# A change to a kernel

A Trainium2 kernel in raw Bass. Each change is traced through the code before it is run; then its result is given, and at the end why.

## The inputs

From the reference program:

~~~python
kernel_name = 'mk_hybrid_d1_jaxref_r4_8af4b9'
~~~

The reference program's inputs, by name, type and shape:

~~~text
L0_attn_a_x: float32 [16, 512, 256]
L0_attn_a_w_qkv: float32 [768, 256]
L0_attn_a_w_out: float32 [256, 256]
L0_attn_a_b_out: float32 [256]
L0_attn_b_Wk: float32 [256, 256]
L0_attn_b_bk: float32 [256]
L0_attn_b_gk: float32 [256]
L0_attn_b_betak: float32 [256]
L0_attn_b_Wq: float32 [256, 256]
L0_attn_b_bq: float32 [256]
L0_attn_b_gq: float32 [256]
L0_attn_b_betaq: float32 [256]
L0_attn_b_Wv: float32 [256, 256]
L0_attn_b_bv: float32 [256]
L0_attn_b_gv: float32 [256]
L0_attn_b_betav: float32 [256]
L0_ffn_router_w: float32 [256, 8]
L0_ffn_w1: float32 [256, 1024]
L0_ffn_b1: float32 [1024]
L0_ffn_w2: float32 [1024, 256]
L0_ffn_b2: float32 [256]
~~~

## The kernel

This version passes the check below. Parts that the changes do not touch are left out, as marked.

~~~python
from contextlib import ExitStack
import concourse.bass as bass
from concourse import mybir
F32 = mybir.dt.float32
F32R = mybir.dt.float32r
BF16 = mybir.dt.bfloat16
ALU = mybir.AluOpType
ACT = mybir.ActivationFunctionType
X_AXIS = mybir.AxisListType.X
P = 128
PARTS = ("hi", "lo")
class Turn:
# ... lines 13 to 24 left out
def at(turn, per_turn, k):
    if isinstance(turn, Turn):
        count = turn.offset * per_turn + k
        value = turn.multiples[turn.scale * per_turn]
        return value + count if count else value
    return turn * per_turn + k
def tiles_of(half):
    return range(4) if half is None else range(2 * half, 2 * half + 2)
def hybrid_block(nc, x, w_qkv, w_out, b_out, w_kqv, b_kqv, kq_gain, v_gain, v_beta,
                 router_w, w1, b1, w2, b2, out):
    NB, N, D = x.shape
# ... lines 36 to 43 left out
    with ExitStack() as ctx:
        def sb(name, shape, dt=F32, cx=ctx):
            return cx.enter_context(nc.sbuf_tensor(name, shape, dt))
        def split(name, shape):
            return [sb(f"{name}_{part}", shape, F32R) for part in PARTS]
        def sem(name):
            return ctx.enter_context(nc.semaphore(name))
# ... lines 51 to 72 left out
        mvA, mvF, mvK = sb("mvA", [P, T, 2]), sb("mvF", [P, T, 2]), sb("mvK", [P, T, 3, 2])
        rsA, rsF, rsK = sb("rsA", [P, T]), sb("rsF", [P, T]), sb("rsK", [P, T, 3])
# ... lines 75 to 85 left out
        xn_a = sb("xn_a", [P, T, D])
        xn_b = sb("xn_b", [P, T, D])
        xT_s = split("xT", [P, C, N])
# ... lines 89 to 108 left out
        x1 = sb("x1", [P, T, D])
        x1T_s = split("x1T", [P, C, N])
        x2 = sb("x2", [P, T, D])
        kqT_s = split("kqT", [P, 2 * C, N])
        x3 = sb("x3", [P, T, D])
        x3T_s = split("x3T", [P, C, N])
# ... lines 115 to 117 left out
        X = ctx.enter_context(nc.psum_tensor("X", [P, 2, 512], F32))
        Y = ctx.enter_context(nc.psum_tensor("Y", [P, 2, 512], F32))
        O = ctx.enter_context(nc.psum_tensor("O", [P, 2, 512], F32))
# ... lines 121 to 123 left out
        a_stats a_mv a_ve a_rstd a_xn a_xnT a_xT_hi a_xT_lo
        a_q a_q_exp a_q_relu a_q_f a_q_hi a_q_lo
        a_kv a_kv_exp a_kv_relu a_k_f a_k_hi a_k_lo a_v_hi a_v_lo
        a_km a_km_part a_km_f a_km_hi a_km_lo a_att a_den a_den_eps a_z a_attn a_attn_hi a_attn_lo
        a_res a_out a_x1 a1_stats a1_mv a1_ve a1_rstd a1_xn a1_xnT a1_xT_hi a1_xT_lo
        f_router f_logits_T f_router_turn f_logit_hi f_logits f_top f_shift f_exp f_psum f_prec f_p2 f_tsum f_trec f_comb_p f_comb f_b2 f_res
        f_h f_h_hi f_gelu f_h_lo f_o f_y f_y_tile
        half_out half_sum half_stats half_mv half_ve half_rstd half_xn half_xnT half_xT_hi half_xT_lo
        b_stats b_mv b_ve b_rstd b_xn b_res b_xnT b_xT_hi b_xT_lo
        b_kqv b_kqv_stats b_kqv_mv b_kqv_ve b_kqv_rstd b_kqv_n b_v_g b_v_f b_v_hi b_v_lo
        b_kq_n b_kT b_kT_f b_kT_hi b_kT_lo b_qT b_qT_f0 b_qT_f1 b_qT_hi b_qT_lo
        b_sc b_max b_prob b_pT b_pT_hi b_pT_lo b_rec b_out b_x3
        b3_stats b3_mv b3_ve b3_rstd b3_xn b3_xnT b3_xT_hi b3_xT_lo""".split()
        S = {n: sem(n) for n in names}
        A1_FIRST, B_FIRST, B3_LAST, F_LAST = range(4)
        def step(name, kind, b, half, place):
            return (S[f"half_{kind}"], place + 1) if half == 0 else (S[name], at(b, 1, 1))
        def norm_step(pre, kind, b, half, place):
            return step(f"{pre}_{kind}", kind, b, half, place)
        W_QKV, W_OUT, W_R, W_1, W_2, W_KQV = range(6)
        w_in = [sem(f"w_in{n}") for n in range(6)]
        places, base = [], 0
        for src, dst in ((w_qkv, wqkv_s), (w_out, wout_s),
                         (router_w, [wr_s[:, :, 0:E], wr_s[:, :, E:2 * E]]), (w1, w1_s), (w2, w2_s), (w_kqv, wkqv_s)):
            chunks, width = src.shape[0] // P, src.shape[1]
            view = stage[:, base:base + chunks * width].rearrange("p (c n) -> p c n", c=chunks)
            places.append((src, dst, view))
            base += chunks * width
        NWT = len(places)
        WARM = (20, 12, 6, 24, 16, 6, 16)
        NCONST = 10
        block = ctx.enter_context(nc.Block())
        @block.sync
        def _(sp):
            def load_x(b, peeled=False):
                if not (peeled and b == 0):
                    sp.wait_ge(S["a_x1"], at(b, 1, 0))
                sp.dma_start(x_in[:], x[bass.ds(b, 1)].rearrange("o (t p) d -> p (o t) d", p=P)) \
                    .then_inc(S["x_in"], 16)
            def store_out(b):
                sp.wait_ge(S["f_y"], 2 * b + 3)
                sp.dma_start(out[bass.ds(b, 1)].rearrange("o (t p) d -> p (o t) d", p=P), xn_b[:]) \
                    .then_inc(S["x_out"], 16)
            load_x(0, True)
            for n, (src, dst, view) in enumerate(places):
                sp.dma_start(view, src.rearrange("(c p) n -> p c n", p=P)).then_inc(w_in[n], 16)
                if n == W_OUT:
                    sp.dma_start(bias_f[:], b_kqv).then_inc(S["bias_in"], 16)
            sp.dma_start(kq_gain_sb[:], kq_gain).then_inc(S["small_in"], 16)
            sp.dma_start(b1_sb[:], b1).then_inc(S["small_in"], 16)
            sp.dma_start(bout_sb[:], b_out.partition_broadcast(P)).then_inc(S["small_in"], 16)
            sp.dma_start(b2_sb[:], b2.partition_broadcast(P)).then_inc(S["small_in"], 16)
            sp.dma_start(v_gain_sb[:], v_gain.partition_broadcast(P)).then_inc(S["small_in"], 16)
            sp.dma_start(v_beta_sb[:], v_beta.partition_broadcast(P)).then_inc(S["x_out"], 16)
            sp.wait_ge(S["bias_part"], 5)
            sp.wait_ge(S["zeroed"], 1)
            for row in range(3):
                sp.dma_start(bkqv_rows[row:row + 1, :], bias_b[0:1, row, :]).then_inc(S["bias_rows"], 16)
            load_x(1)
            load_x(2)
            with sp.Fori(1, NB - 2) as i:
                load_x(i + 2)
                store_out(i - 1)
            store_out(NB - 3)
            store_out(NB - 2)
            for t in range(T):
                sp.wait_ge(S["f_y_tile"], t + 1)
                sp.dma_start(out[NB - 1, t * P:(t + 1) * P, :], xn_b[:, t, :]).then_inc(S["x_out"], 16)
            sp.wait_ge(S["x_out"], 16 * (NB + T))
        @block.tensor
        def _(pe):
            def mm3(dst, l_hi, l_lo, r_hi, r_lo, start, stop):
                pe.matmul(dst, l_hi, r_hi, start=start, stop=False, skip_group_check=True)
                pe.matmul(dst, l_hi, r_lo, start=False, stop=False, skip_group_check=True)
                return pe.matmul(dst, l_lo, r_hi, start=False, stop=stop, skip_group_check=True)
# ... lines 199 to 201 left out
            def turn(dst, src, done):
                for c in range(C):
                    for t in range(T):
                        op = pe.transpose(dst[:, c, t * P:(t + 1) * P], src[:, t, c * P:(c + 1) * P], ident[:])
                op.then_inc(done, 1)
            def turn_half(pre, dst, src, b, half, place):
                pe.wait_ge(*norm_step(pre, "xn", b, half, place))
                for t in tiles_of(half):
                    for c in range(C):
                        op = pe.transpose(dst[:, c, t * P:(t + 1) * P], src[:, t, c * P:(c + 1) * P], ident[:])
                op.then_inc(norm_step(pre, "xnT", b, half, place)[0], 1)
            def a_turn(b, prev):
# ... lines 214 to 216 left out
                elif b != 0:
                    pe.wait_ge(S["a1_xT_lo"], at(b, 1, 0))
                turn(X, xn_a, S["a_xnT"])
            def a_q(b, prev):
# ... lines 221 to 223 left out
                for passes in (HI_MOVING, LO_MOVING):
                    if passes is LO_MOVING:
                        pe.wait_ge(S["a_xT_lo"], at(b, 1, 1))
                    for m in range(C):
                        for k in range(C):
                            for w, x in passes:
                                op = pe.matmul(Y[:, m, :], wqkv_s[w][:, k, m * P:(m + 1) * P], xT_s[x][:, k, :],
                                               start=(k == 0 and passes is HI_MOVING and w == HI),
                                               stop=(k == C - 1 and passes is LO_MOVING), skip_group_check=True)
                op.then_inc(S["a_q"], 1)
            def a_kv(b, pair):
                dst = (X, Y)[pair]
                if pair:
                    pe.wait_ge(S["a_q_relu"], at(b, 1, 1))
                for t in range(2):
                    tok = slice((2 * pair + t) * P, (2 * pair + t + 1) * P)
                    for k in range(C):
                        op = mm3(dst[:, t, :], xT_s[0][:, k, tok], xT_s[1][:, k, tok],
# ... lines 242 to 252 left out
                                       stop=(t == T - 1), skip_group_check=True)
                op.then_inc(S["a_km"], 1)
            def a_att(b, prev):
                pe.wait_ge(S["a_km_hi"], at(b, 1, 1))
                pe.wait_ge(S["a_q_lo"], at(b, 1, 1))
                if prev:
                    pe.wait_ge(S["b3_xT_lo"], at(b - 1, 1, 0))
                for dst, first, done in ((Y, C, "a_den"), (X, 0, "a_att")):
                    for passes in (HI_STATIONARY, LO_STATIONARY):
                        if dst is Y and passes is LO_STATIONARY:
                            pe.wait_ge(S["a_km_lo"], at(b, 1, 1))
                        for c in range(C):
                            for m, q in passes:
                                op = pe.matmul(dst[:, c, :], km_s[m][:, first + c, :], qT_s[q][:, c, :],
                                               start=(m == HI and q == HI), stop=(m == LO), skip_group_check=True)
                            if passes is LO_STATIONARY:
                                op.then_inc(S[done], 1)
            def a_out(b, halves=False):
                for passes, ready in ((HI_STATIONARY, "a_attn_hi"), (LO_STATIONARY, "a_attn_lo")):
                    for c in range(C):
                        pe.wait_ge(S[ready], at(b, C, c + 1))
                        if c == 0 and passes is HI_STATIONARY:
                            pe.wait_ge(S["a_attn"], at(b, C, C))
                        for t in range(T):
                            for a, w in passes:
                                op = pe.matmul(X[:, t // 2, (t % 2) * D:(t % 2 + 1) * D],
                                               xT_s[a][:, c, t * P:(t + 1) * P], wout_s[w][:, c, :],
                                               start=(c == 0 and a == HI and w == HI and t % 2 == 0),
                                               stop=(c == C - 1 and a == LO), skip_group_check=True)
# ... lines 282 to 290 stand in the diff
                for c in range(C):
                    for part in range(2):
                        op = pe.matmul(O[:, 0, :], wr_s[:, c, :], xs[part][:, c, :], start=(c == 0 and part == 0),
                                       stop=(c == C - 1 and part == 1))
                op.then_inc(S["f_router"], 1)
            def f_router_turn(r):
                pe.wait_ge(S["f_logits_T"], at(r, 1, 1))
                for t in range(T):
                    op = pe.transpose(O[:, 1, t * P:(t + 1) * P], logits_T[:, t * P:(t + 1) * P], ident[:])
                op.then_inc(S["f_router_turn"], 1)
            def f_h(r, f, xs):
                if not (r is 0 and f < 2):
                    pe.wait_ge(S["f_gelu"], at(r, NF, f - 1))
                ch = slice(f * P, (f + 1) * P)
                for k in range(C):
                    op = mm3(H[f % 2][:], w1_s[0][:, k, ch], w1_s[1][:, k, ch], xs[0][:, k, :], xs[1][:, k, :],
                             k == 0, k == C - 1)
                op.then_inc(S["f_h"], 1)
            def f_o(r, f, halves=False):
                pe.wait_ge(S["f_h_hi"], at(r, NF, f + 1))
                if f == 0:
                    pe.wait_ge(S["f_logits"], at(r, 1, 1))
                for passes in (HI_STATIONARY, LO_STATIONARY):
                    if passes is LO_STATIONARY:
                        pe.wait_ge(S["f_h_lo"], at(r, NF, f + 1))
                    for t in range(T):
                        for h, w in passes:
                            op = pe.matmul(O[:, t // 2, (t % 2) * D:(t % 2 + 1) * D],
                                           h_s[f % HR][h][:, t * P:(t + 1) * P], w2_s[w][:, f, :],
                                           start=(f == 0 and h == HI and w == HI and t % 2 == 0),
                                           stop=(f == NF - 1 and h == LO), skip_group_check=True)
                        if halves and passes is LO_STATIONARY and t == 1:
                            op.then_inc(S["half_out"], 1)
                op.then_inc(S["f_o"], 1)
            def b_turn(b):
                pe.wait_ge(S["b_xn"], at(b, 1, 1))
                turn(Y, xn_b, S["b_xnT"])
            def b_kqv(b, t):
                dst = (Y, X)[t % 2]
                if t == 0:
# ... lines 331 to 337 stand in the diff
                tok = slice(t * P, (t + 1) * P)
                for bank, col, width in ((0, 0, 2 * D), (1, 2 * D, D)):
                    cols = slice(col, col + width)
                    if t >= 2:
                        pe.wait_ge(S[("b_kq_n", "b_kqv_n")[bank]], at(b, T, t - 1))
                    pe.matmul(dst[:, bank, 0:width], ones_b[:], bkqv_rows[:, cols], start=True, stop=False,
                              skip_group_check=True)
                    for k in range(C):
                        op = mm3(dst[:, bank, 0:width], xT_s[0][:, k, tok], xT_s[1][:, k, tok],
                                 wkqv_s[0][:, k, cols], wkqv_s[1][:, k, cols], False, k == C - 1)
                op.then_inc(S["b_kqv"], 1)
            def b_kq_turn(b, which):
                dst, done = ((Y, S["b_kT"]), (X, S["b_qT"]))[which]
                for t in range(T):
                    if which == 0 and t == 0:
                        pe.wait_ge(S["b_kqv_n"], at(b, T, 3))
                    elif which == 0 and t == T - 1:
                        pe.wait_ge(S["b_kq_n"], at(b, T, T))
                    elif which == 1 and t == 0:
                        pe.wait_ge(S["b_kqv_n"], at(b, T, T))
                    for c in range(C):
                        ch = slice((which * C + c) * P, (which * C + c + 1) * P)
                        op = pe.transpose(dst[:, c, t * P:(t + 1) * P], kq_n[:, t, ch], ident[:])
                op.then_inc(done, 1)
            def b_scores(b, pair):
                dst = (Y, X)[pair]
                if pair == 0:
                    pe.wait_ge(S["b_kT_hi"], at(b, C, C))
                    pe.wait_ge(S["b_qT_hi"], at(b, C, C))
                    pe.wait_ge(S["b_kT_f"], at(b, C, C))
                for k, q in ((HI, HI), (LO, HI), (HI, LO)):
                    if pair == 0 and k == LO:
                        pe.wait_ge(S["b_kT_lo"], at(b, 1, 1))
                    if pair == 0 and q == LO:
                        pe.wait_ge(S["b_qT_lo"], at(b, C, C))
                    for t in range(2):
                        for c in range(C):
                            op = pe.matmul(dst[:, t, :], kqT_s[k][:, c, (2 * pair + t) * P:(2 * pair + t + 1) * P],
                                           kqT_s[q][:, C + c, :], start=(k == HI and q == HI and c == 0),
                                           stop=(q == LO and c == C - 1), skip_group_check=True)
                op.then_inc(S["b_sc"], 1)
            def b_prob_turn(b, pair):
                dst = (Y, X)[pair]
# ... lines 381 to 387 left out
            def b_out(b, halves=False):
# ... lines 389 to 391 left out
                for passes in (HI_STATIONARY, LO_STATIONARY):
                    if passes is LO_STATIONARY:
                        pe.wait_ge(S["b_pT_lo"], at(b, 2, 2))
                    for t in range(T):
# ... lines 396 to 401 left out
                        if halves and passes is LO_STATIONARY and t == 1:
                            op.then_inc(S["half_out"], 1)
                op.then_inc(S["b_out"], 1)
            def b3_turn(b):
                pe.wait_ge(S["b3_xn"], at(b, 1, 1))
                turn(X, xn_b, S["b3_xnT"])
            def phase_1(i, has_a, has_prev, r):
                f_h(r, 0, x1T_s)
                f_h(r, 1, x1T_s)
                if has_prev:
                    b_out(i - 1)
                f_router(r, x1T_s)
                f_h(r, 2, x1T_s)
                if has_a:
                    a_turn(i + 1, has_prev)
                f_router_turn(r)
                f_h(r, 3, x1T_s)
                if has_a:
                    a_q(i + 1, has_prev)
                    a_kv(i + 1, 0)
                    a_kv(i + 1, 1)
                f_o(r, 0)
                f_o(r, 1)
                if has_prev:
                    if has_a:
                        pe.wait_ge(S["a_v_lo"], at(i + 1, 2, 1))
                    b3_turn(i - 1)
                f_h(r, 4, x1T_s)
                f_o(r, 2)
                if has_a:
                    a_km(i + 1)
                f_h(r, 5, x1T_s)
                f_o(r, 3)
                if has_a:
                    a_att(i + 1, has_prev)
                f_h(r, 6, x1T_s)
                f_o(r, 4)
                f_h(r, 7, x1T_s)
                f_o(r, 5)
# ... lines 441 to 468 stand in the diff
                    f_o(r, 2)
                    f_h(r, 5, x3T_s)
                b_kqv(i, 2)
                b_kqv(i, 3)
                if has_prev:
# ... lines 474 to 479 stand in the diff
                    f_h(r, 7, x3T_s)
                    f_o(r, 5)
                b_scores(i, 0)
                b_scores(i, 1)
                if has_prev:
                    f_o(r, 6)
                    f_o(r, 7)
                b_prob_turn(i, 0)
                b_prob_turn(i, 1)
            def keep_warm(n):
                for _ in range(n):
                    pe.matmul(H[1][:].rearrange("p (a n) -> p a n", n=P), ones_b[:],
                              ones_b[:].unsqueeze(1).to_broadcast([P, N // P, P]), start=True, stop=True)
            pe.wait_ge(S["pool_const"], 2)
            keep_warm(WARM[0])
            pe.wait_ge(S["pool_const"], 4)
            a_turn(0, False)
            pe.wait_ge(S["w_lo"], W_QKV + 1)
            a_q(0, False)
            a_kv(0, 0)
            a_kv(0, 1)
            pe.wait_ge(S["pool_const"], NCONST)
            keep_warm(WARM[1])
            a_km(0)
            keep_warm(WARM[2])
            a_att(0, False)
            keep_warm(WARM[3])
            pe.wait_ge(S["w_lo"], W_OUT + 1)
            pe.wait_ge(S["bias_rows"], 3 * 16)
            a_out(0, True)
            keep_warm(WARM[4])
            turn_half("a1", X, xn_a, 0, 0, A1_FIRST)
            turn_half("a1", Y, xn_a, 0, 1, A1_FIRST)
            keep_warm(WARM[5])
            pe.wait_ge(S["w_lo"], W_KQV + 1)
# ... lines 515 to 520 stand in the diff
                phase_2(i, True, True, run + 1)
            phase_1(NB - 1, False, True, 2 * NB - 3)
            phase_2(NB - 1, False, True, 2 * NB - 2)
            b_out(NB - 1, True)
            keep_warm(WARM[6])
            turn_half("b3", X, xn_b, NB - 1, 0, B3_LAST)
            turn_half("b3", Y, xn_b, NB - 1, 1, B3_LAST)
            pe.wait_ge(S["b3_xT_lo"], NB)
            r = 2 * NB - 1
            f_router(r, x3T_s)
            f_h(r, 0, x3T_s)
            f_router_turn(r)
            f_h(r, 1, x3T_s)
            for f in range(NF):
                if f + 2 < NF:
                    f_h(r, f + 2, x3T_s)
                f_o(r, f, f == NF - 1)
        def q_exp(b):
            return tmp[:] if b is 0 else x2[:].rearrange("p (c t) d -> p c (t d)", c=C)
        def by_chunk(tiles):
            return tiles.rearrange("p t (c d) -> p t c d", c=C)
        @block.scalar
        def _(act):
            def take_hi(dst, src, ready, value, done):
                act.wait_ge(ready, value)
                act.activation(dst, src, ACT.Copy).then_inc(done, 1)
            def take_hi_half(dst, src, pre, b, half, place):
                tok = slice(half * (N // 2), (half + 1) * (N // 2))
                ready, value = norm_step(pre, "xnT", b, half, place)
                take_hi(dst[:, :, tok], src[:, :, tok], ready, value, norm_step(pre, "xT_hi", b, half, place)[0])
# ... lines 551 to 556 left out
            def a_kv(b, pair):
                src = (X, Y)[pair]
                act.wait_ge(S["a_kv"], at(b, 2, pair + 1))
                if b is 0 and pair == 0:
# ... lines 561 to 568 left out
            def a_den(b):
                if b is 0:
# ... lines 571 to 575 left out
            def a_attn_hi(b, c):
                act.wait_ge(S["a_attn"], at(b, C, c + 1))
                act.activation(xT_s[0][:, c, :], q_f[:, c, :], ACT.Copy).then_inc(S["a_attn_hi"], 1)
            def f_logits_T(r):
                act.wait_ge(S["f_router"], at(r, 1, 1))
                act.activation(logits_T, O[:, 0, :], ACT.Copy).then_inc(S["f_logits_T"], 1)
            def f_gelu(r, f):
                act.wait_ge(S["f_h"], at(r, NF, f + 1))
                if not (r is 0 and f < 2):
                    act.wait_ge(S["f_h_lo"], at(r, NF, f - 1))
                if not (r is 0 and f < HR):
# ... lines 587 to 594 left out
            def b_kq_gain(b, which, c, dst, done):
                g = 2 * C * which + c
                act.wait_ge(S[("b_kT", "b_qT")[which]], at(b, 1, 1))
                act.activation(dst, (Y, X)[which][:, c, :], ACT.Identity, bias=kq_gain_sb[:, g + C:g + C + 1],
# ... lines 599 to 609 left out
            def b_exp(b, t):
                src = (Y, X)[t // 2]
# ... lines 612 to 614 left out
            def phase_1(i, has_a, has_prev, r):
                f_gelu(r, 0)
                f_gelu(r, 1)
                f_logits_T(r)
                f_gelu(r, 2)
                if has_a:
                    take_hi(xT_s[0][:], X[:], S["a_xnT"], at(i + 1, 1, 1), S["a_xT_hi"])
                f_gelu(r, 3)
                if has_a:
                    a_q(i + 1)
                    a_kv(i + 1, 0)
                    a_kv(i + 1, 1)
                    a_q_hi(i + 1)
                f_exp(r)
                if has_prev:
                    take_hi(x3T_s[0][:], X[:], S["b3_xnT"], at(i, 1, 0), S["b3_xT_hi"])
                f_gelu(r, 4)
                f_gelu(r, 5)
                if has_a:
                    a_den(i + 1)
                f_gelu(r, 6)
                if has_a:
                    a_attn_hi(i + 1, 0)
                f_gelu(r, 7)
                if has_a:
                    a_attn_hi(i + 1, 1)
            def phase_2(i, has_a, has_prev, r):
                if has_prev:
                    f_gelu(r, 0)
                    f_gelu(r, 1)
                    f_logits_T(r)
                    f_gelu(r, 2)
                if i is 0:
                    take_hi_half(xT_s[0], Y, "b", i, 0, B_FIRST)
                    take_hi_half(xT_s[0], O, "b", i, 1, B_FIRST)
                else:
                    take_hi(xT_s[0][:], Y[:], S["b_xnT"], at(i, 1, 1), S["b_xT_hi"])
                if has_prev:
# ... lines 653 to 659 stand in the diff
                    f_gelu(r, 6)
                b_kq(i)
                if has_prev:
                    f_gelu(r, 7)
                b_v_hi(i)
                for t in range(T):
                    b_exp(i, t)
                for pair in range(2):
                    take_hi(kqT_s[0][:, 2 * pair:2 * pair + 2, :], (Y, X)[pair][:], S["b_pT"], at(i, 2, pair + 1),
                            S["b_pT_hi"])
            def w_hi(n):
                src, dst, view = places[n]
                act.wait_ge(w_in[n], 16)
                if n == W_R:
                    act.wait_ge(S["pool_const"], NCONST)
                act.activation(dst[0][:, :, :], view, ACT.Copy).then_inc(S["w_hi"], 1)
            w_hi(W_QKV)
            w_hi(W_OUT)
            take_hi(xT_s[0][:], X[:], S["a_xnT"], 1, S["a_xT_hi"])
            w_hi(W_R)
            w_hi(W_1)
            a_q(0)
            act.wait_ge(S["w_lo"], W_OUT + 1)
            a_kv(0, 0)
            a_kv(0, 1)
            a_q_hi(0)
            w_hi(W_2)
            w_hi(W_KQV)
            a_den(0)
# ... lines 689 to 691 left out
            take_hi_half(x1T_s[0], X, "a1", 0, 0, A1_FIRST)
            take_hi_half(x1T_s[0], Y, "a1", 0, 1, A1_FIRST)
# ... lines 694 to 696 left out
            with act.Fori(1, NB - 1) as loop_i:
# ... lines 698 to 700 left out
            phase_1(NB - 1, False, True, 2 * NB - 3)
            phase_2(NB - 1, False, True, 2 * NB - 2)
            take_hi_half(x3T_s[0], X, "b3", NB - 1, 0, B3_LAST)
            take_hi_half(x3T_s[0], Y, "b3", NB - 1, 1, B3_LAST)
            f_logits_T(2 * NB - 1)
            f_gelu(2 * NB - 1, 0)
            f_exp(2 * NB - 1)
            for f in range(1, NF):
                f_gelu(2 * NB - 1, f)
        @block.vector
        def _(dve):
# ... lines 712 to 728 left out
            def norm_apply(b, pre, src, dst, mv, rs, half=None, place=None):
                dve.wait_ge(*norm_step(pre, "rstd", b, half, place))
                for t in tiles_of(half):
                    op = dve.tensor_scalar(dst[:, t, :], src[:, t, :], mv[:, t, 0:1], rs[:, t:t + 1],
                                           ALU.subtract, ALU.mult)
                op.then_inc(norm_step(pre, "xn", b, half, place)[0], 1)
            def xT_lo_half(dst, src, hi, pre, b, half, place):
                tok = slice(half * (N // 2), (half + 1) * (N // 2))
                ready, value = norm_step(pre, "xT_hi", b, half, place)
                take_lo(dst[:, :, tok], src[:, :, tok], hi[:, :, tok], ready, value,
                        norm_step(pre, "xT_lo", b, half, place)[0])
# ... lines 740 to 742 left out
            def a_norm(b):
                if b is not 0:
                    dve.wait_ge(S["a1_xnT"], at(b, 1, 0))
                norm_apply(b, "a", x_in, xn_a, mvA, rsA)
# ... lines 747 to 763 left out
            def a_v(b, pair):
                tiles = slice(2 * pair, 2 * pair + 2)
                take_lo(v_s[1][:, tiles, :, 0:P], by_chunk((X, Y)[pair][:, :, D:2 * D]), v_s[0][:, tiles, :, 0:P],
# ... lines 767 to 777 left out
            def a_z(b, c, half):
                if half == 0:
                    dve.wait_ge(S["a_den_eps"], at(b, C, c + 1))
                tok = slice(half * (N // 2), (half + 1) * (N // 2))
                dve.reciprocal(tmp[:, c, tok], tmp[:, c, tok]).then_inc(S["a_z"], 1)
            def a_attn(b, c):
# ... lines 784 to 787 left out
                dve.tensor_tensor(q_f[:, c, :], X[:, c, :], tmp[:, c, :], ALU.mult).then_inc(S["a_attn"], 1)
            def a_attn_lo(b, c):
                take_lo(xT_s[1][:, c, :], q_f[:, c, :], xT_s[0][:, c, :], S["a_attn_hi"], at(b, C, c + 1), S["a_attn_lo"])
            def a_x1(b, half=None):
                dve.wait_ge(*step("a_out", "out", b, half, A1_FIRST))
                dve.wait_ge(S["a_res"], at(b, 1, 1))
                if b is not 0:
                    dve.wait_ge(S["f_y"], at(b, 2, -2) if b is not 1 else 1)
                banks = slice(0, 2) if half is None else slice(half, half + 1)
                dve.tensor_tensor(x1[:].rearrange("p (a t) d -> p a (t d)", a=2)[:, banks, :], X[:, banks, :],
                                  x_in[:].rearrange("p (a t) d -> p a (t d)", a=2)[:, banks, :], ALU.add) \
                    .then_inc(step("a_x1", "sum", b, half, A1_FIRST)[0], 1)
            def a1_stats(b, half=None):
                dve.wait_ge(*step("a_x1", "sum", b, half, A1_FIRST))
                norm_stats(b, "a1", x1, stA, mvA, half, A1_FIRST)
            def a1_norm(b):
                norm_apply(b, "a1", x1, xn_a, mvA, rsA)
            def f_logits(r):
                rows = O[:, 1, :].rearrange("p (t n) -> p t n", t=T)
# ... lines 807 to 836 left out
            def f_lo(r, f):
                if not (r is 0 and f < HR):
                    dve.wait_ge(S["f_o"], at(r, NF, f + 1 - HR))
                take_lo(h_s[f % HR][1][:], h_f[f % 2][:], h_s[f % HR][0][:], S["f_gelu"], at(r, NF, f + 1), S["f_h_lo"])
            def f_y_tile(t, res, dst):
                return dve.scalar_tensor_tensor(dst[:, t, :], O[:, t // 2, (t % 2) * D:(t % 2 + 1) * D],
                                                comb[:, t:t + 1], res[:, t, :], ALU.mult, ALU.add)
            def f_y(r, res, dst, b=None, half=None):
                dve.wait_ge(S["f_comb"], at(r, 1, 1))
                dve.wait_ge(S["f_res"], at(r, 1, 1))
                if half == 0:
                    dve.wait_ge(S["half_out"], B_FIRST + 1)
                else:
                    dve.wait_ge(S["f_o"], at(r, NF, NF))
                if b is not None:
                    dve.wait_ge(S["b_res"], at(b, 1, 1))
                for t in tiles_of(half):
                    op = f_y_tile(t, res, dst)
                op.then_inc(step("f_y", "sum", r, half, B_FIRST)[0], 1)
            def b_norm(b, has_prev, half=None):
                if has_prev:
                    dve.wait_ge(S["f_y"], at(b, 2, 0))
                    dve.wait_ge(S["b3_xnT"], at(b, 1, 0))
                else:
                    dve.wait_ge(*step("f_y", "sum", 0, half, B_FIRST))
                norm_stats(b, "b", x2, stF, mvF, half, B_FIRST)
            def b_kqv(b, t):
                src = (Y, X)[t % 2]
# ... lines 865 to 874 left out
            def b_kqv_n(b, t):
                src = (Y, X)[t % 2]
# ... lines 877 to 889 left out
            def b_kq(b):
# ... lines 891 to 895 left out
                b_gain(q_f, X, 1, 1).then_inc(S["b_qT_f1"], 1)
# ... lines 897 to 904 left out
            def b_max(b, pair):
                dve.wait_ge(S["b_sc"], at(b, 2, pair + 1))
                dve.tensor_reduce(row_negmax[:, 2 * pair:2 * pair + 2], (Y, X)[pair][:], X_AXIS, ALU.max,
                                  negate=True).then_inc(S["b_max"], 1)
            def b_pT_lo(b, pair):
                js = slice(2 * pair, 2 * pair + 2)
                take_lo(kqT_s[1][:, js, :], (Y, X)[pair][:], kqT_s[0][:, js, :], S["b_pT_hi"], at(b, 2, pair + 1),
                        S["b_pT_lo"])
            def b_x3(b, half=None):
# ... lines 914 to 919 left out
                for t in tiles_of(half):
                    op = dve.scalar_tensor_tensor(x3[:, t, :], Y[:, t // 2, (t % 2) * D:(t % 2 + 1) * D],
                                                  row_rec[:, t:t + 1], x2[:, t, :], ALU.mult, ALU.add)
                op.then_inc(step("b_x3", "sum", b, half, B3_LAST)[0], 1)
            def b3_stats(b, half=None):
                dve.wait_ge(*step("b_x3", "sum", b, half, B3_LAST))
                norm_stats(b, "b3", x3, stF, mvF, half, B3_LAST)
            def b3_norm(b, half=None):
                if not (b is 0):
                    dve.wait_ge(S["x_out"], at(b, 16, 16))
                norm_apply(b, "b3", x3, xn_b, mvF, rsF, half, B3_LAST)
            def xT_lo(dst, src, hi, pre, b):
                take_lo(dst[:], src[:], hi[:], S[f"{pre}_xT_hi"], at(b, 1, 1), S[f"{pre}_xT_lo"])
            def phase_1(i, has_a, has_prev, r):
                if has_a:
# ... lines 935 to 937 left out
                if has_a:
# ... lines 939 to 942 left out
                if has_a:
                    xT_lo(xT_s[1], X, xT_s[0], "a", i + 1)
                f_lo(r, 2)
                f_logits(r)
                f_top(r)
                if has_prev:
                    b3_norm(i - 1)
                if has_a:
                    a_q(i + 1)
                f_lo(r, 3)
                if has_a:
                    a_v(i + 1, 0)
                    a_k(i + 1, 0)
                    a_v(i + 1, 1)
                    a_k(i + 1, 1)
                    a_q_lo(i + 1)
                f_comb(r)
                if has_prev:
                    xT_lo(x3T_s[1], X, x3T_s[0], "b3", i - 1)
                f_lo(r, 4)
                if has_a:
                    a_km(i + 1)
                f_lo(r, 5)
                if has_a:
                    a_z(i + 1, 0, 0)
                    a_z(i + 1, 0, 1)
                f_lo(r, 6)
                if has_a:
                    a_attn(i + 1, 0)
                    a_z(i + 1, 1, 0)
# ... lines 973 to 1010 stand in the diff
                b_kqv(i, 1)
                b_kqv_n(i, 0)
# ... lines 1013 to 1022 stand in the diff
                    f_comb(r)
                    f_lo(r, 7)
                b_max(i, 0)
                b_max(i, 1)
                b_v_lo(i)
                b_pT_lo(i, 0)
                b_pT_lo(i, 1)
                if has_prev:
                    f_y(r, x3, xn_b, i)
            def w_lo(n):
                src, dst, view = places[n]
                take_lo(dst[1][:, :, :], view, dst[0][:, :, :], S["w_hi"], n + 1, S["w_lo"])
            dve.memset(z_eps[:], 1e-6).then_inc(S["z_eps"], 1)
            a_stats(0)
            a_norm(0)
            w_lo(W_QKV)
            w_lo(W_OUT)
            xT_lo(xT_s[1], X, xT_s[0], "a", 0)
            w_lo(W_R)
            w_lo(W_1)
            a_q(0)
            for pair in range(2):
                a_k(0, pair)
                a_v(0, pair)
            a_q_lo(0)
            w_lo(W_2)
            a_km(0)
            w_lo(W_KQV)
# ... lines 1051 to 1056 left out
            for half in range(2):
                a_x1(0, half)
                a1_stats(0, half)
            for half in range(2):
                norm_apply(0, "a1", x1, xn_a, mvA, rsA, half, A1_FIRST)
            for half in range(2):
                xT_lo_half(x1T_s[1], (X, Y)[half], x1T_s[0], "a1", 0, half, A1_FIRST)
            phase_1(0, True, False, 0)
            phase_2(0, True, False, 0)
            with dve.Fori(1, NB - 1) as loop_i:
# ... lines 1067 to 1069 left out
            phase_1(NB - 1, False, True, 2 * NB - 3)
            phase_2(NB - 1, False, True, 2 * NB - 2)
            for half in range(2):
                b_x3(NB - 1, half)
                b3_stats(NB - 1, half)
            for half in range(2):
                b3_norm(NB - 1, half)
            for half in range(2):
                xT_lo_half(x3T_s[1], (X, Y)[half], x3T_s[0], "b3", NB - 1, half, B3_LAST)
            r = 2 * NB - 1
# ... lines 1080 to 1088 left out
            for t in range(T):
                if t % 2 == 0:
                    dve.wait_ge(*((S["half_out"], F_LAST + 1) if t == 0 else (S["f_o"], at(r, NF, NF))))
                f_y_tile(t, x3, xn_b).then_inc(S["f_y_tile"], 1)
        @block.gpsimd
        def _(pool):
# ... lines 1095 to 1098 left out
            def rstd(dst, ve, mv, ready, added, done, width):
# ... lines 1100 to 1103 left out
                pool.tensor_tensor(dst, ve, neg_half[:, 0:width], ALU.pow).then_inc(done, 1)
# ... lines 1105 to 1118 left out
            def b_res(b):
                pool.wait_ge(S["b_xn"], at(b, 1, 1))
                pool.tensor_tensor(x2[:], x2[:], xn_b[:], ALU.add).then_inc(S["b_res"], 1)
# ... lines 1122 to 1132 left out
            def phase_1(i, has_a, has_prev, r):
                if has_a:
                    norm_rstd(i + 1, "a", veA, mvA, rsA)
                if has_prev:
                    norm_rstd(i - 1, "b3", veF, mvF, rsF)
                if has_a:
                    a_res(i + 1)
                f_res(r, x1)
                for half in (0, 1) if i is 0 else (None,):
                    norm_rstd(i, "b", veF, mvF, rsF, half, B_FIRST)
            def phase_2(i, has_a, has_prev, r):
                if has_a:
                    norm_rstd(i + 1, "a1", veA, mvA, rsA)
# ... lines 1146 to 1184 left out
            for half in range(2):
                norm_rstd(0, "a1", veA, mvA, rsA, half, A1_FIRST)
            phase_1(0, True, False, 0)
            phase_2(0, True, False, 0)
            with pool.Fori(1, NB - 1) as loop_i:
# ... lines 1190 to 1192 left out
            phase_1(NB - 1, False, True, 2 * NB - 3)
            phase_2(NB - 1, False, True, 2 * NB - 2)
            for half in range(2):
                norm_rstd(NB - 1, "b3", veF, mvF, rsF, half, B3_LAST)
            f_res(2 * NB - 1, x3)
# ... lines 1198 to 1229 left out
~~~

## The check

Each version is built for the chip and then run in the instruction-level simulator with its race detector on. The run must end, and the outputs must be finite and agree with the reference within bounds. A version can fail by a data race, a semaphore race, a deadlock, NaN or inf, wrong values, a read of memory that it has not written, or a refusal by the build. The simulator fills memory that was never written with NaN and refuses most reads of bytes that still belong to an earlier tile.

## Change 1, to the kernel above

~~~diff
--- before.py
+++ after.py
@@ -282,9 +282,9 @@
                             if halves and c == C - 1 and passes is LO_STATIONARY and t == 1:
                                 op.then_inc(S["half_out"], 1)
                 op.then_inc(S["a_out"], 1)
-            def a1_turn(b):
+            def a1_turn(b, dst):
                 pe.wait_ge(S["a1_xn"], at(b, 1, 1))
-                turn(X, xn_a, S["a1_xnT"])
+                turn(dst, xn_a, S["a1_xnT"])
             def f_router(r, xs):
                 if r is not 0:
                     pe.wait_ge(S["f_y"], at(r, 1, 0))
@@ -331,7 +331,9 @@
                     pe.wait_ge(S["b_xT_hi"], at(b, 1, 1))
                     pe.wait_ge(S["b_xT_lo"], at(b, 1, 1))
                 elif t == 1:
-                    if not (b is NB - 1):
+                    if b is 0:
+                        pe.wait_ge(S["a_x1"], 2)
+                    elif not (b is NB - 1):
                         pe.wait_ge(S["a1_xT_lo"], at(b, 1, 2))
                     else:
                         pe.wait_ge(S["b3_xT_lo"], at(b, 1, 0))
@@ -441,28 +443,26 @@
                 f_o(r, 6)
                 f_o(r, 7, i is 0)
             def phase_2(i, has_a, has_prev, r):
-                if has_prev:
+                if i is 0:
+                    turn_half("b", Y, xn_b, i, 0, B_FIRST)
+                    turn_half("b", O, xn_b, i, 1, B_FIRST)
+                    a_out(i + 1)
+                else:
                     pe.wait_ge(S["b3_xT_lo"], at(i, 1, 0))
                     f_h(r, 0, x3T_s)
                     f_h(r, 1, x3T_s)
-                if has_a:
-                    a_out(i + 1)
-                if has_prev:
+                    if has_a:
+                        a_out(i + 1)
                     f_router(r, x3T_s)
                     f_h(r, 2, x3T_s)
                     f_router_turn(r)
                     f_h(r, 3, x3T_s)
-                if i is 0:
-                    turn_half("b", Y, xn_b, i, 0, B_FIRST)
-                    turn_half("b", O, xn_b, i, 1, B_FIRST)
-                else:
                     b_turn(i)
-                if has_prev:
                     f_o(r, 0)
                     f_o(r, 1)
                     f_h(r, 4, x3T_s)
-                if has_a:
-                    a1_turn(i + 1)
+                    if has_a:
+                        a1_turn(i + 1, X)
                 b_kqv(i, 0)
                 b_kqv(i, 1)
                 if has_prev:
@@ -474,6 +474,8 @@
                     f_o(r, 3)
                     f_h(r, 6, x3T_s)
                     f_o(r, 4)
+                else:
+                    a1_turn(i + 1, O)
                 b_kq_turn(i, 0)
                 b_kq_turn(i, 1)
                 if has_prev:
@@ -515,6 +517,7 @@
             pe.wait_ge(S["a1_xT_lo"], 1)
             phase_1(0, True, False, 0)
             phase_2(0, True, False, 0)
+            pe.wait_ge(S["a1_xT_lo"], 2)
             with pe.Fori(1, NB - 1) as loop_i:
                 i, run = turns(pe, loop_i)
                 phase_1(i, True, True, run)
@@ -653,7 +656,7 @@
                     f_gelu(r, 3)
                     f_gelu(r, 4)
                 if has_a:
-                    take_hi(x1T_s[0][:], X[:], S["a1_xnT"], at(i, 1, 2), S["a1_xT_hi"])
+                    take_hi(x1T_s[0][:], (O if i is 0 else X)[:], S["a1_xnT"], at(i, 1, 2), S["a1_xT_hi"])
                 if has_prev:
                     f_exp(r)
                     f_gelu(r, 5)
@@ -973,38 +976,42 @@
                 f_lo(r, 7)
                 if has_a:
                     a_z(i + 1, 1, 1)
+                if i is 0:
+                    for half in range(2):
+                        f_y(r, x1, x2, half=half)
+                        b_norm(i, has_prev, half)
+                if has_a:
                     a_attn(i + 1, 1)
                     a_attn_lo(i + 1, 0)
                     a_attn_lo(i + 1, 1)
-                for half in (0, 1) if i is 0 else (None,):
-                    f_y(r, x1, x2, half=half)
-                    b_norm(i, has_prev, half)
+                if i is not 0:
+                    f_y(r, x1, x2)
+                    b_norm(i, has_prev)
             def phase_2(i, has_a, has_prev, r):
-                if has_prev:
+                if i is 0:
+                    for half in range(2):
+                        norm_apply(i, "b", x2, xn_b, mvF, rsF, half, B_FIRST)
+                    for half in range(2):
+                        xT_lo_half(xT_s[1], (Y, O)[half], xT_s[0], "b", i, half, B_FIRST)
+                    a_x1(i + 1)
+                    a1_stats(i + 1)
+                else:
                     f_lo(r, 0)
-                if has_a:
-                    a_x1(i + 1)
-                for half in (0, 1) if i is 0 else (None,):
-                    norm_apply(i, "b", x2, xn_b, mvF, rsF, half, B_FIRST)
-                if has_prev:
+                    if has_a:
+                        a_x1(i + 1)
+                    norm_apply(i, "b", x2, xn_b, mvF, rsF)
                     f_logits(r)
-                if has_a:
-                    a1_stats(i + 1)
-                if has_prev:
+                    if has_a:
+                        a1_stats(i + 1)
                     f_lo(r, 1)
                     f_lo(r, 2)
                     f_top(r)
-                if has_a:
-                    a1_norm(i + 1)
-                if i is 0:
-                    for half in range(2):
-                        xT_lo_half(xT_s[1], (Y, O)[half], xT_s[0], "b", i, half, B_FIRST)
-                else:
+                    if has_a:
+                        a1_norm(i + 1)
                     xT_lo(xT_s[1], Y, xT_s[0], "b", i)
-                if has_prev:
                     f_lo(r, 3)
-                if has_a:
-                    xT_lo(x1T_s[1], X, x1T_s[0], "a1", i + 1)
+                    if has_a:
+                        xT_lo(x1T_s[1], X, x1T_s[0], "a1", i + 1)
                 b_kqv(i, 0)
                 if has_prev:
                     f_lo(r, 4)
@@ -1013,10 +1020,14 @@
                 b_kqv_n(i, 1)
                 if has_prev:
                     f_lo(r, 5)
+                else:
+                    a1_norm(i + 1)
                 b_kqv(i, 2)
                 b_kqv(i, 3)
                 b_kqv_n(i, 2)
                 b_kqv_n(i, 3)
+                if i is 0:
+                    xT_lo(x1T_s[1], O, x1T_s[0], "a1", i + 1)
                 b_kq(i)
                 if has_prev:
                     f_lo(r, 6)
~~~

### Trace

1. The diff, hunk by hunk:
 - PE `a1_turn(b, dst)`: the target bank pair becomes a parameter.
 - PE `b_kqv(b, 1)`: for b = 0 it waits `a_x1 >= 2` instead of `a1_xT_lo`.
 - PE `phase_2`: for i = 0 the order is now `turn_half` into Y, `turn_half` into O, `a_out(1)`; other i keep the old order.
 - PE `phase_2`, later: for i = 0 `a1_turn(1, O)` comes after `b_kqv(0, 3)`.
 - PE before the loop: `pe.wait_ge(S["a1_xT_lo"], 2)`.
 - ACT `phase_2`: `take_hi(x1T_s[0])` reads O for i = 0.
 - DVE `phase_1`: for i = 0 both `f_y`/`b_norm` halves move ahead of `a_attn(1, 1)`, `a_attn_lo(1, 0)` and `a_attn_lo(1, 1)`.
 - DVE `phase_2`: for i = 0 the b norm and both `xT_lo_half` calls run before `a_x1(1)` and `a1_stats(1)`.
 - DVE, later: `a1_norm(1)` goes after `b_kqv_n(0, 1)`, and `xT_lo(x1T_s[1], O, ...)` after `b_kqv_n(0, 3)`.

2. `a1_turn` with O. Both X and O are `[P, 2, 512]` F32 PSUM tensors, so the transposes `dst[:, c, t * P:(t + 1) * P]` fit (C = 2, T = 4) and are legal for PE.
 Is O free at that time? Its earlier content is the half-1 b transpose, read by ACT `take_hi_half(xT_s[0], O, ...)` and DVE `xT_lo_half`. `b_kqv(0, 0)` waits `b_xT_hi >= 1` and `b_xT_lo >= 1` on PE before `a1_turn`, and the half-1 forms increment those names. That closes the O reuse.

3. `b_kqv(0, 1)` writes X. The previous content of X is `a_out(1)`, read by `a_x1(1)`.
 `a_x1(0)` is done in halves: half 0 increments `half_sum`, half 1 increments `a_x1` to 1. `a_x1(1)` brings it to 2. The new wait of 2 therefore follows the read of X. The old wait was for the a1 transpose in X, which has moved to O. Closed.

4. The DVE move in `phase_1(0)`. Can `f_y(0, ...)` before `a_attn(1, 1)` block for ever?
 `f_y` needs `half_out` and `f_o >= 8`. PE's `f_o(0, 7)` needs `f_h_hi` and `f_h_lo` for f = 7. ACT issues `f_gelu(r, 7)` before `a_attn_hi(i + 1, 1)`, and DVE issues `f_lo(r, 7)` before the moved block. No cycle appears.
 `f_y` writes x2, which is also `q_exp(1)` scratch. DVE `a_q(1)` is earlier on the DVE queue, as it was before. The bodies of `a_q` are left out, and the relation to it is unchanged.

5. PE order in `phase_2(0)`. The question is who uses xT_s around the moved `a_out(1)`. The writers of the attention operand are:
 - ACT `a_attn_hi`: `act.activation(xT_s[0][:, c, :], q_f[:, c, :], ACT.Copy)`
 - DVE `a_attn_lo`: `take_lo(xT_s[1][:, c, :], q_f[:, c, :], xT_s[0][:, c, :], ...)`

 The reader is PE `a_out`: `op = pe.matmul(X[:, t // 2, ...], xT_s[a][:, c, t * P:(t + 1) * P], wout_s[w][:, c, :], ...)`.
 The b transpose lands in the same two tensors: ACT `take_hi_half(xT_s[0], Y, "b", i, 0, B_FIRST)` and `take_hi_half(xT_s[0], O, "b", i, 1, B_FIRST)`, then DVE `xT_lo_half(xT_s[1], (Y, O)[half], xT_s[0], "b", ...)`. So `a_out(1)` must finish reading xT_s before the b copies begin.

6. What ordered this before? PE issued `a_out(1)` and then `turn_half("b", ...)`. The `half_xnT` and `b_xnT` increments sat on transposes behind the `a_out` matmuls. The Trainium skill's TensorE page says matmuls start and complete in program order, and that a PE transpose is a matmul with transpose mode on. So ACT's wait on the increment also covered the reads by `a_out`.

7. After the change, the same waits by hand.
 - DVE: `a_attn(1, 1)`, `a_attn_lo(1, 0)`, `a_attn_lo(1, 1)`, then `norm_apply` half 0 (`half_xn` to B_FIRST + 1 = 2), half 1 (`b_xn` to 1).
 - PE: waits `half_xn >= 2`, four transposes into Y, `half_xnT` to 2; waits `b_xn >= 1`, four transposes into O, `b_xnT` to 1; only then `a_out(1)`.
 - ACT: `a_attn_hi(1, 1)`, then `take_hi` with `half_xnT >= 2`, which writes `xT_s[0][:, :, 0:256]`; then with `b_xnT >= 1`, which writes `xT_s[0][:, :, 256:512]`.

 The body of `take_hi` is printed in full, `act.wait_ge(ready, value)` and one activation. `take_hi_half` adds no wait, and the i = 0 arm of ACT `phase_2` stands between printed lines with nothing before it but `has_prev` work, which is off.

8. Could another wait hold the ACT write until `a_out` is over? `a_out(1)` increments `a_out`, whose printed waiter is DVE `a_x1(1)`, and DVE issues that after both `xT_lo_half` calls. The ACT copies wait on nothing later than the transposes.
 In the other direction, could `a_out(1)` be finished before the copies? It is issued after the half-1 transposes, and the half-0 copy needs only the half-0 transposes. `a_out`'s waits are `a_attn_hi`, `a_attn` and `a_attn_lo`, all met before `norm_apply`. They say nothing of `half_xT_hi` or `b_xT_hi`.
 So the ACT writes to `xT_s[0]` and the PE reads in `a_out(1)` are on two engines with nothing between them, on the same bytes.

9. The low part has the same gap. DVE `xT_lo_half` writes `xT_s[1]` after `half_xT_hi` and `b_xT_hi`, while `a_out`'s LO_STATIONARY pass reads `xT_s[1]`. Nothing orders these either. When the copy wins, `a_out(1)` multiplies normalised x2 instead of attention for batch 1, so values would be wrong as well.

10. Remaining places. `a1_turn(1, O)` waits `a1_xn >= 2`, and DVE issues `a1_norm(1)` after `b_kqv_n(0, 1)`, which precedes PE's need of it. PE `b_kqv(0, 2)` and `b_kqv(0, 3)` wait on `b_kq_n`/`b_kqv_n` of tiles 0 and 1, which come before `a1_norm` on DVE. ACT reads O at `a1_xnT >= 2` before `b_kq(0)`, whose bank turn on PE follows `a1_turn`. No cycle shows.
 The loop's first `f_h(r, 0, x1T_s)` and the reuse of O by `f_router` are covered by `pe.wait_ge(S["a1_xT_lo"], 2)`.

11. Weighing. The O reuse, the X wait and the DVE order all close. The xT_s overlap does not: with `a_out(1)` moved behind the b transposes, and `a_x1(1)`, which waits on `a_out`, moved behind both `xT_lo_half` calls, no edge is left between its reads and the copies that overwrite xT_s. The missing edge holds on every schedule and is met in `phase_2(0)`, ahead of any output comparison. The forecast is a data race on xT_s between PE and ACT (and DVE), with wrong values only as its consequence.

Verdict before the run: it fails with a data race (chance of passing: 4 in 100).

### Result

The version failed with a data race.

~~~text
RaceCondition: Single-core race (core 0)
WRITE(xT_hi) without proper synchronization with prior op READ(xT_hi) which is PE instruction #422, but this WRITE is only synchronized with PE instructions through #416.
Prior Instruction I-600 :  PE Matmult out=[dt.float32@X_set:[[1024, 128], [1, 256]]] in=[dt.float32r@wout_lo_set:[[512, 128], [1, 256]], dt.float32r@xT_hi_set:[[1024, 128], [1, 128]]] start_tensor_calc=False stop_tensor_calc=False tile_size=(128, 128) tile_position=(0, 0) 
Current Instruction I-2443 : ACT Activation wait:S[half_xnT]>=2 out=[dt.float32r@xT_hi_set:[[1024, 128], [512, 2], [1, 256]]] in=[dt.float32@Y_set:[[1024, 128], [512, 2], [1, 256]], 0, 1, 0] func=ActivationFunctionType.Copy  update:S[half_xT_hi]++1
~~~

## Trying a fix

Steps 7 to 9 found it: ACT I-2443, released by `half_xnT` >= 2, is ordered through PE #416, while #422, an `a_out(1)` matmul, still reads xT_hi. A repair that leaves both copies in xT_s needs an `a_out` edge before them; an ACT wait keeps the changed PE order and covers DVE through `half_xT_hi`.

~~~diff
--- before.py
+++ after.py
@@ -649,4 +649,5 @@
                     f_gelu(r, 2)
                 if i is 0:
+                    act.wait_ge(S["a_out"], at(i + 1, 1, 1))
                     take_hi_half(xT_s[0], Y, "b", i, 0, B_FIRST)
                     take_hi_half(xT_s[0], O, "b", i, 1, B_FIRST)
~~~

`a_out` reaches 2 on the last matmul of `a_out(1)`, so both ACT copies follow its reads, and the DVE low copies follow ACT. The new wait closes no cycle: `a_out(1)` needs only attention work already ahead on ACT and DVE, and `a_out(2)` needs later ACT work, so the count is safe. The remaining risk is a second fault in the left-out bodies around the moved `f_y` or the transpose in O. Chance of passing: 88 in 100.

The patched version passed the check.

The pass confirms the wait on `a_out` for this schedule; the patched version was not run on a chip. It cures the fault: the two copies can no longer overlap `a_out(1)`, whose operand they overwrite. By the code, putting `a_out(1)` back ahead of `turn_half` would also do, but it would take back that part of the change, and it was not run. The forecast's "needs only attention work" is too narrow: on PE `a_out(1)` also queues behind `half_xn` and `b_xn`, both raised earlier on DVE than `xT_lo_half`.

## Why change 1 failed

The deciding rule is that engines are ordered only by semaphores, and a wait covers what the signalling engine had finished by the increment, not what it issues afterwards. The same ACT lines were safe before the change because `a_out` preceded the transposes on PE, and matmuls complete in program order (the Trainium skill's TensorE page). A chip could be harmed too, since a winning copy feeds normalised x2 to `a_out(1)`; not run there.

The trace in hindsight. Steps 5 to 8 decided the case and hold. Step 9's second race, DVE on `xT_s[1]`, is not in the message; it follows from the code, and the ACT wait closes it as well, because the lo copies wait for the hi copies. Step 4 rested partly on the left-out body of `a_q`, step 9 on the left-out definition of `LO_STATIONARY`, and step 10 on the left-out body of `b_kqv_n`. The pass of the patched version, which keeps the moved `f_y`, the O target and the `a_x1` wait, bears out steps 2, 3, 4 and 10 for the simulator.

To carry over. When an instruction is moved behind one that raises a semaphore on the same engine, check whether another engine's wait on that semaphore was also what kept its accesses off the bytes that the moved instruction reads or writes.
